# A change to a kernel

A Trainium2 kernel in raw Bass. Each change is traced through the code before it is run; then its result is given, and at the end why.

## The inputs

From the reference program:

~~~python
kernel_name = 'mk_flamingo_gated_d1_seqx_r4_9b02d5'
~~~

The reference program's inputs, by name, type and shape:

~~~text
x: float32 [1, 2048, 256]
ctx_1024: float32 [1, 1601, 256]
g_xattn: float32 [1]
g_ffn: float32 [1]
L0_xattn_ln_l_w: float32 [256]
L0_xattn_ln_l_b: float32 [256]
L0_xattn_ln_c_w: float32 [256]
L0_xattn_ln_c_b: float32 [256]
L0_xattn_Wq: float32 [256, 1024]
L0_xattn_Wkv: float32 [256, 2048]
L0_xattn_Wo: float32 [1024, 256]
L0_xattn_bo: float32 [256]
L0_ffn_w_gate: float32 [768, 256]
L0_ffn_w_up: float32 [768, 256]
L0_ffn_w_down: float32 [256, 768]
~~~

## The kernel

This version passes the check below. Parts that the changes do not touch are left out, as marked.

~~~python
from contextlib import ExitStack
import concourse.bass as bass
from concourse import mybir
ALU = mybir.AluOpType
ACT = mybir.ActivationFunctionType
AX_X = mybir.AxisListType.X
F32 = mybir.dt.float32
F32R = mybir.dt.float32r
I16 = mybir.dt.int16
I32 = mybir.dt.int32
U16T = mybir.dt.uint16
P = 128
N, S, DM = 2048, 1601, 256
H, DH = 16, 64
FF = 768
QB = 32
KT = DM // P
PAIRS = H // 2
NB = 512
NBS = N // NB
NT = N // P
ST = -(-S // P)
SLAST = S - (ST - 1) * P
SB = -(-S // NB)
LN3 = ST + NT
SEGS = PAIRS * NBS
WQ0 = SEGS // 2 - 2
ORDER = [(t // NBS, t % NBS) for t in range(SEGS - 2 * NBS)]
# ... lines 29 to 31 left out
DENS = [(t, t + 1) for t in range(0, WT0 - 1, 2)] + [(t,) for t in range(WT0 - 1, SEGS - 1)]
E_BUFS = 6
EPS = 1e-5
CLIP = 11.0
EXP_LO, EXP_HI = 1.6701700790245659e-05, 59874.14171519782
MAGIC = 12582912.0
QMAX = 32767.0
ROOT_MAGIC = 1597463007.0
NEWTON = 3
WMAX = 7.0
U16 = 65536.0
FT = FF // P
WBLK = FF // QB
FC = 2 * NB
FCH = FT * N // FC
def rows_of(st):
    return P if st < ST - 1 else SLAST
def cols_of(b):
    return min(NB, S - b * NB)
class Seg:
    def __init__(self, t0):
        self.t0 = t0
    def count(self, per_segment, c):
        return per_segment * self.t0 + c
    def next(self):
        return Seg(self.t0 + 1)
def first_of(p):
    return ORDER.index((p, 0))
def last_of(p):
    return ORDER.index((p, NBS - 1))
def kv_blocks(t):
    if t < SEGS - 2 * NBS:
        return [(t // NBS + 1, t % NBS)] if t else [(1, 0)]
    return {WT0 - 3: [(PAIRS - 1, 0)], WT0 - 2: [(PAIRS - 1, 1)], WT0 - 1: [(PAIRS - 1, 2), (PAIRS - 1, 3)]}.get(t, [])
def turn_of(t):
    return next((i for i, segs in enumerate(DENS) if t in segs), None)
def turn_in(t):
    return next((i for i, segs in enumerate(DENS) if segs[-1] == t - 1), None)
def rows_turned(i):
    return sum(2 * len(segs) for segs in DENS[:i])
def y_segments(t):
    if t <= WT0:
        return [t - 3] if t >= 3 else []
    return [t - 3, t - 2] if t == WT0 + 1 else [t - 2]
# ... lines 76 to 91 left out
def job_table():
    order = [("cT", b, k) for b in range(SB) for k in range(KT)]
    order += [("lT", 0, k) for k in range(KT)] + [("q", 0)]
    order += [("k", 0, b) for b in range(SB)] + [("v", 0, b) for b in range(SB)]
    for t in range(SEGS):
        order += [key for _, key in segment_jobs(t)]
    order += [("den", SEGS - 1)]
    return {key: n for n, key in enumerate(order)}
JOBS = job_table()
def bank_of(key):
    return JOBS[key] % 2
def place_of(key, seg):
    return JOBS[key] // 2
def attention_ffn(nc, x, ctx_rows, g_xattn, g_ffn, ln_l_w, ln_l_b, ln_c_w, ln_c_b,
                  Wq, Wkv, Wo, bo, w_gate, w_up, w_down, out):
    inv_rows = nc.dram_tensor("inv_rows", (4, NB), F32).ap()
    with ExitStack() as ctx:
        def sb(name, shape, dt=F32, stack=ctx):
            return stack.enter_context(nc.sbuf_tensor(name, shape, dt))
        def sem(name):
            return ctx.enter_context(nc.semaphore(name))
        xacc = sb("xacc", [P, NT, DM])
        z = sb("z", [P, NT, DM])
        ident = sb("ident", [P, P])
        ones = sb("ones", [P, P])
# ... lines 117 to 124 left out
        wdT = sb("wdT", [P, 2, FT, DM], F32R)
# ... lines 126 to 128 left out
        with ExitStack() as att:
# ... lines 130 to 142 left out
            wo_g = sb("wo_g", [P, 2, DM], stack=att)
            wdown1 = sb("wdown1", [P, FF], stack=att)
            wsc = sb("wsc", [P, 6, 3, WBLK], stack=att)
            e_flat = e_buf[:, :, :, :].rearrange("p a b n -> p (a b n)")
            crow = e_flat[:, 0:ST * DM].rearrange("p (t d) -> p t d", d=DM)
        with ExitStack() as ffn:
            fsc = sb("fsc", [P, 5, 4], stack=ffn)
            frow = sb("frow", [1, 5, 4], stack=ffn)
            pre = sb("pre", [1, 5], stack=ffn)
            gt = sb("gt", [P, FT, N], stack=ffn)
            with ExitStack() as first:
                hT = sb("hT", [P, 2, KT, N], F32R, stack=first)
                up = sb("up", [P, FT, N], stack=first)
            ui = sb("ui", [P, FT, N], I16, stack=ffn)
            sb("pad2", [P, (2 * KT * N - FT * N // 2)], stack=ffn)
            ohl = sb("ohl", [P, 2, 2, FT, DM], F32R, stack=ffn)
            oi = sb("oi", [P, 2, FT, DM], I16, stack=ffn)
# ... lines 160 to 162 left out
        gi = zf[:, 2 * FC:3 * FC].bitcast(I16).rearrange("p (a f n) -> p a f n", a=2, f=2)
        su = zf[:, 3 * FC:4 * FC].bitcast(U16T).rearrange("p (a f n) -> p a f n", a=2, f=2)
        wpiece = [zf[:, FF * n:FF * n + FF] for n in range(5)] + [wdown1[:, :]]
        psum = nc.psum_tensor("ps", [P, 8, NB], F32)
        ps = ctx.enter_context(psum)
# ... lines 168 to 182 left out
        summed = sem("summed")
        o_half, o_out = sem("o_half"), sem("o_out")
        den_landed, inv_done, inv_stored, inv_landed = sem("den_landed"), sem("inv_done"), sem("inv_stored"), sem("inv_landed")
        norm_done, last_norm = sem("norm_done"), sem("last_norm")
        y_last_ready, y_last_taken = sem("y_last_ready"), sem("y_last_taken")
        h_norm, h_root, h_top, hT_ready, h_int_a, h_int_v, h_high, h_low = sem("h_norm"), sem("h_root"), sem("h_top"), sem("hT_ready"), sem("h_int_a"), sem("h_int_v"), sem("h_high"), sem("h_low")
        col_ready, colT_ready, max_ready, bc_ready = sem("col_ready"), sem("colT_ready"), sem("max_ready"), sem("bc_ready")
        scale_done = sem("scale_done")
        f1_ready, f1_out = sem("f1_ready"), sem("f1_out")
        gi_done, sig_done, su_done = sem("gi_done"), sem("sig_done"), sem("su_done")
        gs_done, gq_done, ui_done, ui_pool, o_done = sem("gs_done"), sem("gq_done"), sem("ui_done"), sem("ui_pool"), sem("o_done")
        oi_done, o_high, o_low = sem("oi_done"), sem("o_high"), sem("o_low")
        f2_ready, f2_out, stored = sem("f2_ready"), sem("f2_out"), sem("stored")
        block = ctx.enter_context(nc.Block())
        def await_job(eng, key, seg=None):
            eng.wait_ge(job_ready[bank_of(key)], place_of(key, seg) + 1)
        def await_taken(eng, key, seg=None):
            eng.wait_ge(job_taken[bank_of(key)], place_of(key, seg) + 1)
        def await_all_taken(eng, keys, seg=None):
            for bank in range(2):
                mine = [key for key in keys if bank_of(key) == bank]
                if mine:
                    await_taken(eng, max(mine, key=JOBS.get), seg)
        def segments(eng, run):
            for t in range(SEGS):
                run(Seg(t))
        def chunk(a, e):
            f, b = 2 * (e // NBS), e % NBS
            return a[:, f:f + 2, b * NB:(b + 1) * NB]
        def h_piece(j):
            return hi16[:, j * NB:(j + 1) * NB]
        def f1_place(c):
            m, c = divmod(c, FT * NBS)
            return m, c // (2 * NBS) * 2 + c % 2, c // 2 % NBS
        def w_at(m, part, j):
            if m == 2:
                return wdT[:, part, :, :].rearrange("p f d -> p (f d)")[:, j * NB:(j + 1) * NB]
            return wgu[:, m, part, :, :].rearrange("p k f -> p (k f)")[:, j * NB:(j + 1) * NB]
        def await_ui(eng, e):
            eng.wait_ge((ui_pool, ui_done)[e % 2], e // 2 + 1)
        @block.sync
        def _(sp):
            for b in range(SB - 1):
                sp.dma_start(crow[:, 4 * b:4 * b + 4, :],
                             ctx_rows[0, b * NB:(b + 1) * NB, :].rearrange("(t p) d -> p t d", p=P)).then_inc(in_ctx[b], 16)
            sp.dma_start(crow[0:SLAST, ST - 1, :], ctx_rows[0, (ST - 1) * P:S, :]).then_inc(in_ctx[SB - 1], 16)
            def load_x(b):
                sp.dma_start(xacc[:, 4 * b:4 * b + 4, :],
                             x[0, b * NB:(b + 1) * NB, :].rearrange("(t p) d -> p t d", p=P)).then_inc(in_x[b], 16)
            load_x(0)
            for n, a in enumerate((ln_l_w, ln_l_b, ln_c_w, ln_c_b)):
                sp.dma_start(cols[:, n, :], a.rearrange("(k p) -> p k", k=KT), allow_slow_non_contiguous=True).then_inc(in_small, 16)
            for n, a in enumerate((g_xattn, g_ffn)):
                sp.dma_start(gates[:, n:n + 1], a.rearrange("(a n) -> a n", a=1).to_broadcast([P, 1])).then_inc(in_small, 16)
            sp.dma_start(bo_t[:, :], bo.rearrange("(a n) -> a n", a=1).to_broadcast([P, DM])).then_inc(in_small, 16)
            def load_pair(p, parity):
                for n, (w, at) in enumerate(((Wq, 0), (Wkv, 0), (Wkv, H * DH))):
                    sp.dma_start(wst[:, parity, n, :, :],
                                 w[:, bass.ds(P * p + at, P)].rearrange("(k q) n -> q k n", q=P)).then_inc(w_loaded[parity], 16)
                sp.dma_start(wo_raw[:, parity, :], Wo[bass.ds(P * p, P), :]).then_inc(w_loaded[parity], 16)
            load_pair(0, 0)
            for b in range(1, NBS):
                load_x(b)
            load_pair(1, 1)
            def load_ffn_weights():
                await_taken(sp, ("lT", NBS - 1, 1))
                for n, w in enumerate((w_gate, w_up)):
                    sp.dma_start(zf[:, n * FT * DM:(n + 1) * FT * DM].rearrange("p (t d) -> p t d", d=DM),
                                 w.rearrange("(t p) d -> p t d", p=P)).then_inc(in_w, 16)
                for n in range(KT):
                    sp.dma_start(wpiece[4 + n], w_down[P * n:P * n + P, :]).then_inc(in_w, 16)
            def turn_denominator(i):
                segs = DENS[i]
                await_taken(sp, ("den", segs[0]))
                if i:
                    sp.wait_ge(inv_done, i)
                rows = 2 * len(segs)
                for c in range(rows):
                    sp.dma_start(den_spread[QB * c:QB * c + QB, :],
                                 den_row[QB * c:QB * c + 1, :].rearrange("a (p e) -> a p e", p=QB)).then_inc(den_landed, 16)
                sp.wait_ge(inv_done, i + 1)
                sp.dma_start(inv_rows[0:rows, :].rearrange("c (p e) -> (c p) e", p=QB), inv_spread[0:QB * rows, :]).then_inc(inv_stored, 16)
                sp.wait_ge(inv_stored, 16 * (i + 1))
                for j in range(len(segs)):
                    for h in range(2):
                        sp.dma_start(rden[DH * h:DH * h + DH, j, :],
                                     inv_rows[2 * j + h:2 * j + h + 1, :].to_broadcast([DH, NB])).then_inc(inv_landed, 16)
            def run(seg):
                if seg.t0 == NBS:
                    load_ffn_weights()
                if seg.t0 % NBS == NBS - 1 and seg.t0 < SEGS - 2 * NBS:
                    p = (seg.t0 + 5) // NBS
                    await_taken(sp, ("q", seg.t0), seg)
                    sp.wait_ge(wo_scaled, p - 1)
                    load_pair(p, p % 2)
                if turn_in(seg.t0) is not None:
                    turn_denominator(turn_in(seg.t0))
            segments(sp, run)
            for g in range(NT // 2):
                sp.wait_ge(f2_out, g + 1)
                sp.dma_start(out[0, 2 * g * P:(2 * g + 2) * P, :].rearrange("(t p) d -> p t d", p=P),
                             z[:, 2 * g:2 * g + 2, :]).then_inc(stored, 16)
            sp.wait_ge(stored, 16 * (NT // 2))
        @block.gpsimd
        def _(pool):
            pool.memset(ident[:, :], 0.0).then_inc(ident_zero, 1)
            pool.wait_ge(ident_zero, 1)
            pool.affine_select(out=ident[:, :], in_=ident[:, :], compare_op=ALU.not_equal, fill=1.0, base=0,
                               pattern=[[-1, P]], channel_multiplier=1).then_inc(ident_done, 1)
            pool.wait_ge(tanh_done, 1)
            pool.wait_ge(in_small, 16 * 7)
            pool.tensor_scalar(bo_t[:, :], bo_t[:, :], tg[:, 0:1], None, ALU.mult).then_inc(bias_scaled, 1)
            pool.wait_ge(bias_scaled, 1)
            pool.wait_ge(lat_root, 1)
            for t in range(4, NT):
                n = ST + t
                pool.tensor_scalar(z[:, t, :], xacc[:, t, :], lnt[:, 1, n:n + 1], lnt[:, 3, n:n + 1],
                                   ALU.mult, ALU.add).then_inc(lat_pool, 1)
            pool.wait_ge(lat_norm, 4)
            pool.wait_ge(lat_pool, NT - 4)
            def run(seg):
                t0 = seg.t0
                p, b = ORDER[t0]
                if b == 0:
                    pool.wait_ge(w_loaded[p % 2], (p // 2 + 1) * 64)
                    if p >= 2:
                        await_job(pool, ("y", last_of(p - 2), 1), seg)
                    pool.tensor_tensor(wo_g[:, p % 2, :], wo_raw[:, p % 2, :], tg[:, 0:1].to_broadcast([P, DM]),
                                       ALU.mult).then_inc(wo_scaled, 1)
            segments(pool, run)
            for e in range(FCH):
                pool.wait_ge(sig_done, e + 1)
                if e >= 2:
                    pool.wait_ge(gs_done, e - 1)
                pool.tensor_scalar(su[:, e % 2, :, :], sg[:, e % 2, :, :], U16, 1.0, ALU.mult, ALU.mult).then_inc(su_done, 1)
            pool.wait_ge(scale_done, 3)
            for e in range(0, FCH, 2):
                pool.tensor_scalar(chunk(ui, e), chunk(up, e), fsc[:, 2, 2:3], 1.0, ALU.mult, ALU.mult).then_inc(ui_pool, 1)
        @block.scalar
        def _(act):
            act.wait_ge(in_small, 16 * 7)
            nc.scalar.activation(tg[:, :], gates[:, :], ACT.Tanh).then_inc(tanh_done, 1)
            def take_T(key, dst, n, w):
                k = key[2]
                await_job(act, key)
                nc.scalar.activation(dst[:, k, key[1] * NB:key[1] * NB + w], ps_m[:, bank_of(key), 0:w], ACT.Identity,
                                     bias=cols[:, n + 1, k:k + 1], scale=cols[:, n, k:k + 1]).then_inc(job_taken[bank_of(key)], 1)
            def q_take(seg, t):
                key = ("q", t)
                await_job(act, key, seg)
                nc.scalar.copy(qb[:, t % 2, :], ps_m[:, bank_of(key), :]).then_inc(job_taken[bank_of(key)], 1)
            def k_take(seg, p, b):
                key, w = ("k", p, b), cols_of(b)
                await_job(act, key, seg)
                nc.scalar.copy(kb[p % 2][:, b * NB:b * NB + w], ps_m[:, bank_of(key), 0:w]).then_inc(job_taken[bank_of(key)], 1)
            def v_take(seg, p, b):
                key = ("v", p, b)
                await_job(act, key, seg)
                if b < SB - 1:
                    nc.scalar.copy(vb[:, p % 2, 4 * b:4 * b + 4, :],
                                   ps_m[:, bank_of(key), :].rearrange("p (t n) -> p t n", n=P)).then_inc(job_taken[bank_of(key)], 1)
                else:
                    if p < 2:
                        act.wait_ge(padded, 3)
                    nc.scalar.copy(vb[0:SLAST, p % 2, ST - 1, :], ps_m[0:SLAST, bank_of(key), 0:P]).then_inc(job_taken[bank_of(key)], 1)
            for b in range(SB):
                for k in range(KT):
# ... lines 350 to 357 left out
            def w_take(m, j):
                key = ("wT", m, j)
                await_job(act, key)
                nc.scalar.copy(w_at(m, 0, j), ps_m[:, bank_of(key), :]).then_inc(w_high, 1)
            def den_take(seg, i):
                key = ("den", DENS[i][0])
                await_job(act, key, seg)
                if i:
                    act.wait_ge(den_landed, 16 * rows_turned(i))
                nc.scalar.copy(den_row[:, :], ps_m[:, bank_of(key), :]).then_inc(job_taken[bank_of(key)], 1)
            def h_normalise(t):
                n = LN3 + t
                nc.scalar.activation(z[:, t, :], xacc[:, t, :], ACT.Identity,
                                     bias=lnt[:, 3, n:n + 1], scale=lnt[:, 1, n:n + 1]).then_inc(h_norm, 1)
            def half_out(seg, t):
                act.wait_ge(pv_done, Seg(t).count(ST, ST))
                if t >= 3:
                    await_job(act, ("y", t - 3, 1), seg)
                nc.scalar.copy(oT[:, t % 3, :], ps_o[:, 0, :]).then_inc(o_half, 1)
            def run(seg):
                t0 = seg.t0
                for st in range(ST):
# ... lines 380 to 386 left out
                    nc.scalar.activation(e_buf[:, g % E_BUFS, :, :], sc[:, g % 2, :, :], ACT.Exp,
                                         scale=float(DH) ** -0.5).then_inc(exp_done, 1)
                    if st == 1 and t0 >= 1:
                        half_out(seg, t0 - 1)
# ... lines 391 to 418 left out
                            h_normalise(n)
            segments(act, run)
            half_out(Seg(SEGS), SEGS - 1)
            act.wait_ge(h_root, 3)
            for n in range(NT - NBS, NT - NBS + 2):
                h_normalise(n)
            act.wait_ge(scale_done, 1)
            for j in range(KT * NBS):
                k, b = j % KT, j // KT
                if k == 0:
                    act.wait_ge(hT_ready, max(j, 6) + 1)
                    nc.scalar.activation(h_piece(j), ps[:, j, :], ACT.Copy, scale=fsc[:, 0, 2:3]).then_inc(h_int_a, 1)
                act.wait_ge((h_int_a, h_int_v)[k], b + 1)
                nc.scalar.copy(hT[:, 0, k, b * NB:(b + 1) * NB], h_piece(j)).then_inc(h_high, 1)
            half = FT * NBS
            def f1_take(c):
                m, f, b = f1_place(c)
                act.wait_ge(f1_ready, c + 1)
                nc.scalar.copy((gt, up)[m][:, f, b * NB:(b + 1) * NB], ps[:, c % 7, :]).then_inc(f1_out, 1)
            for c in range(half):
                f1_take(c)
            for e in range(FCH):
                f1_take(half + 2 * e)
                f1_take(half + 2 * e + 1)
                if e == 0:
                    act.wait_ge(scale_done, 2)
                    act.wait_ge(h_low, KT * NBS)
                if e >= 2:
                    act.wait_ge(su_done, e - 1)
                    act.wait_ge(gs_done, e - 1)
                nc.scalar.activation(gi[:, e % 2, :, :], chunk(gt, e), ACT.Copy, scale=fsc[:, 1, 2:3]).then_inc(gi_done, 1)
                act.wait_ge(gi_done, e + 1)
                nc.scalar.activation(sg[:, e % 2, :, :], gi[:, e % 2, :, :], ACT.Sigmoid, scale=fsc[:, 1, 1:2]).then_inc(sig_done, 1)
            act.wait_ge(scale_done, 3)
            for e in range(FCH):
                if e >= 2:
                    act.wait_ge(o_done, e - 1)
                nc.scalar.activation(gi[:, e % 2, :, :], chunk(gt, e), ACT.Copy, scale=fsc[:, 3, 2:3]).then_inc(gq_done, 1)
                if e % 2:
                    nc.scalar.activation(chunk(ui, e), chunk(up, e), ACT.Copy, scale=fsc[:, 2, 2:3]).then_inc(ui_done, 1)
            for g in range(NT // 2):
                act.wait_ge(oi_done, g + 1)
                if g >= 2:
                    act.wait_ge(f2_ready, g - 1)
                nc.scalar.copy(ohl[:, g % 2, 0, :, :], oi[:, g % 2, :, :]).then_inc(o_high, 1)
        @block.vector
        def _(dve):
            chain = [0]
            def link(ins):
                chain[0] += 1
                ins.then_inc(dve_chain, 1)
                dve.wait_ge(dve_chain, chain[0])
            def moments(at, src, ready=None):
                for n, a in enumerate(src):
                    if ready and n in ready:
                        dve.wait_ge(ready[n], 16)
                    ins = dve.bn_stats(stats[0:a.shape[0], at + n, :], a)
                link(ins)
                for n, a in enumerate(src):
                    ins = dve.bn_aggr(mv[0:a.shape[0], at + n, :], stats[0:a.shape[0], at + n, :])
                link(ins)
            def inverse_root(*spans):
                for first, end, c1, c0 in spans:
                    ins = dve.tensor_scalar(lnt[:, 0, first:end], mv[:, first:end, 1], c1, c0, ALU.mult, ALU.add)
                link(ins)
                a, y, u = (lnt[:, j, spans[0][0]:spans[-1][1]] for j in range(3))
                link(dve.tensor_scalar(y.bitcast(I32), a.bitcast(I32), 1, None, ALU.logical_shift_right))
                link(dve.tensor_scalar(y.bitcast(I32), y.bitcast(I32), -1.0, ROOT_MAGIC, ALU.mult, ALU.add))
                for _ in range(NEWTON):
                    link(dve.tensor_tensor(u, y, y, ALU.mult))
                    link(dve.scalar_tensor_tensor(out=u, in0=u, scalar=-0.5, in1=a, op0=ALU.mult, op1=ALU.mult))
                    link(dve.scalar_tensor_tensor(out=y, in0=u, scalar=1.5, in1=y, op0=ALU.add, op1=ALU.mult))
            def normalise(at, src, dst, done):
                for n, (a, b) in enumerate(zip(src, dst)):
                    r = a.shape[0]
                    dve.tensor_scalar(b, a, mv[0:r, at + n, 0:1], lnt[0:r, 1, at + n:at + n + 1],
                                      ALU.subtract, ALU.mult).then_inc(done, 1)
            def top(dst, src):
                return dve.tensor_reduce(dst, src, AX_X, ALU.max, apply_absolute_value=True)
            def root_step(first, end, k):
                dve.wait_ge(dve_chain, chain[0])
                a, y, u, m = (lnt[:, j, first:end] for j in range(4))
# ... lines 501 to 518 left out
            def rows_of_block(b):
                return [xacc[:, t, :] for t in range(4 * b, 4 * b + 4)]
            def h_tops(b):
                dve.wait_ge(h_norm, 4 * b + 4)
                top(fst[:, 0, 2 * b:2 * b + 2],
                    z[:, 4 * b:4 * b + 4, :].rearrange("p (a t) d -> p a (t d)", a=2)).then_inc(h_top, 1)
# ... lines 525 to 557 left out
            def w_scales(w):
                blocks = wpiece[w].rearrange("p (n e) -> p n e", e=QB)
                dve.wait_ge(in_w, 64)
                link(top(wsc[:, w, 0, :], blocks))
                link(dve.tensor_scalar(wsc[:, w, 1, :], wsc[:, w, 0, :], 1.0 / WMAX, 1e-12, ALU.mult, ALU.max))
                dve.reciprocal(wsc[:, w, 2, :], wsc[:, w, 1, :]).then_inc(w_inverse, 1)
            def w_integers(w):
                dve.wait_ge(w_scaled, w + 1)
                dve.tensor_scalar(wpiece[w], wpiece[w], MAGIC, MAGIC, ALU.add, ALU.subtract).then_inc(w_round, 1)
            def w_low(m, j):
                key = ("wT", m, j)
                dve.wait_ge(w_high, 3 * m + j + 1)
                dve.tensor_tensor(w_at(m, 1, j), ps_m[:, bank_of(key), :], w_at(m, 0, j).bitcast(F32),
                                  ALU.subtract).then_inc(job_taken[bank_of(key)], 1)
            def w_multiply(w, row, ready, done):
                blocks = wpiece[w].rearrange("p (n e) -> p n e", e=QB)
                dve.wait_ge(ready, w + 1)
                dve.tensor_tensor(blocks, blocks, wsc[:, w, row, :].unsqueeze(2).to_broadcast([P, WBLK, QB]),
                                  ALU.mult).then_inc(done, 1)
            def add_e(seg, st):
                t0, r = seg.t0, rows_of(st)
                if st == 1:
                    a = e_buf[:, (ST * t0) % E_BUFS, :, :]
                else:
                    a = acc[0:r, t0 % 3, :, :]
                    dve.wait_ge(summed, seg.count(ST - 1, st - 1))
                dve.wait_ge(clip_done, seg.count(ST, st + 1))
                dve.tensor_tensor(acc[0:r, t0 % 3, :, :], a, e_buf[0:r, (ST * t0 + st) % E_BUFS, :, :],
                                  ALU.add).then_inc(summed, 1)
            def add_bias(b):
                dve.wait_ge(bias_scaled, 1)
                dve.wait_ge(lat_pool, NT - 4)
                rows = xacc[:, 4 * b:4 * b + 4, :]
                dve.tensor_tensor(rows, rows, bo_t[:, :].unsqueeze(1).to_broadcast([P, 4, DM]), ALU.add).then_inc(bias_added, 1)
            def invert_spread(i):
                dve.wait_ge(den_landed, 16 * rows_turned(i + 1))
                rows = 2 * QB * len(DENS[i])
                dve.reciprocal(inv_spread[0:rows, :], den_spread[0:rows, :]).then_inc(inv_done, 1)
            def scale_out(seg, t):
                i = turn_of(t)
                dve.wait_ge(inv_landed, 16 * rows_turned(i + 1))
                dve.wait_ge(o_out, Seg(t).count(1, 1))
                dve.tensor_tensor(oT[:, t % 3, :], oT[:, t % 3, :], rden[:, DENS[i].index(t), :], ALU.mult).then_inc(norm_done, 1)
            def join_out(seg, t):
                s = Seg(t)
                dve.wait_ge(o_half, s.count(1, 1))
                dve.tensor_tensor(oT[:, t % 3, :], ps_o[:, 1, :], oT[:, t % 3, :], ALU.add).then_inc(o_out, 1)
            def add_y(seg, t, half):
                key = ("y", t, half)
                n0 = 4 * ORDER[t][1] + 2 * half
                await_job(dve, key, seg)
                if t < NBS:
                    dve.wait_ge(bias_added, NBS)
                dst = xacc[:, n0:n0 + 2, :]
                dve.tensor_tensor(dst, ps_m[:, bank_of(key), :].rearrange("p (t d) -> p t d", d=DM), dst,
                                  ALU.add).then_inc(job_taken[bank_of(key)], 1)
            def run(seg):
                t0 = seg.t0
                for st in range(ST):
                    dve.wait_ge(exp_done, seg.count(ST, st + 1))
                    tile = e_buf[:, (ST * t0 + st) % E_BUFS, :, :]
                    dve.tensor_scalar(tile, tile, EXP_LO, EXP_HI, ALU.max, ALU.min).then_inc(clip_done, 1)
                    norm_piece(t0, st, 0)
                    if st >= 2:
# ... lines 622 to 667 left out
            for half in range(2):
                dst = xacc[:, n + 2 * half:n + 2 * half + 2, :]
                dve.wait_ge(y_last_ready, half + 1)
                dve.tensor_tensor(dst, ps_s[:, half, :].rearrange("p (t d) -> p t d", d=DM), dst, ALU.add).then_inc(y_last_taken, 1)
                dve.wait_ge(y_last_taken, half + 1)
                moments(at + 2 * half, [xacc[:, n + 2 * half, :], xacc[:, n + 2 * half + 1, :]])
            for k in range(4 + 3 * NEWTON):
                root_step(at, at + NBS, k)
            normalise(at + 2, [xacc[:, n + 2, :], xacc[:, n + 3, :]], [z[:, n + 2, :], z[:, n + 3, :]], h_norm)
            h_tops(NBS - 1)
            def scale_of(n, w, pieces, turn):
                top(fsc[:, n:n + w, 0], fst[:, n:n + w, 0:pieces]).then_inc(col_ready, 1)
                dve.wait_ge(colT_ready, turn + 1)
                real, row = pre[:, n:n + w], [frow[:, n:n + w, j] for j in range(4)]
                link(top(row[0], ps[0:1, 7, 0:P * w].rearrange("p (w q) -> p w q", q=P)))
                link(dve.scalar_tensor_tensor(out=row[1], in0=row[0], scalar=1.0 / QMAX, in1=real, op0=ALU.mult, op1=ALU.mult))
                link(dve.tensor_scalar(row[2], row[1], 1e-12, None, ALU.max))
                link(dve.reciprocal(row[3], row[2]))
                dve.tensor_tensor(row[3], row[3], real, ALU.mult).then_inc(max_ready, 1)
                dve.wait_ge(bc_ready, turn + 1)
                dve.tensor_copy(fsc[:, n:n + w, 1:3], ps[:, 7, 0:2 * w].rearrange("p (w q) -> p w q", q=2)).then_inc(scale_done, 1)
                dve.wait_ge(scale_done, turn + 1)
            dve.memset(pre[:, :], 1.0).then_inc(h_top, 1)
            dve.wait_ge(h_top, NBS + 1)
            scale_of(0, 1, 2 * NBS, 0)
            link(dve.tensor_scalar(pre[:, 1:3], pre[:, 1:3], frow[:, 0, 2:3], None, ALU.mult))
            def h_integers(j):
                dve.wait_ge(hT_ready, max(j, 6) + 1)
                dve.tensor_scalar(h_piece(j), ps[:, j, :], fsc[:, 0, 2:3], None, ALU.mult).then_inc(h_int_v, 1)
            h_integers(1)
            for j in range(KT * NBS):
                k, b = j % KT, j // KT
# ... lines 700 to 705 left out
            def f1_top(m, e):
                dve.wait_ge(f1_out, pieces * m + 2 * e + 2)
                return top(fst[:, 1 + m, 2 * e:2 * e + 2], chunk((gt, up)[m], e))
            for e in range(FCH):
                ins = f1_top(0, e)
            link(ins)
            scale_of(1, 1, pieces, 1)
            link(dve.tensor_scalar(pre[:, 3:4], frow[:, 1, 2:3], 1.0 / U16, None, ALU.mult))
            for e in range(FCH):
                up_top = f1_top(1, e)
                if e == FCH - 1:
                    link(up_top)
                dve.wait_ge(su_done, e + 1)
                dve.tensor_tensor(chunk(gt, e), gi[:, e % 2, :, :], su[:, e % 2, :, :], ALU.mult).then_inc(gs_done, 1)
                if e >= 1:
                    dve.wait_ge(gs_done, e)
                    top(fst[:, 3, 2 * e - 2:2 * e], chunk(gt, e - 1))
            dve.wait_ge(gs_done, FCH)
            link(top(fst[:, 3, pieces - 2:pieces], chunk(gt, FCH - 1)))
            scale_of(2, 2, pieces, 2)
            link(dve.tensor_tensor(pre[:, 4:5], frow[:, 3, 2:3], frow[:, 2, 2:3], ALU.mult))
            for e in range(FCH):
                dve.wait_ge(gq_done, e + 1)
                await_ui(dve, e)
                dve.tensor_tensor(chunk(gt, e), gi[:, e % 2, :, :], chunk(ui, e), ALU.mult).then_inc(o_done, 1)
                if e >= 1:
                    dve.wait_ge(o_done, e)
                    top(fst[:, 4, 2 * e - 2:2 * e], chunk(gt, e - 1))
            dve.wait_ge(o_done, FCH)
            link(top(fst[:, 4, pieces - 2:pieces], chunk(gt, FCH - 1)))
            scale_of(4, 1, pieces, 3)
            link(dve.tensor_tensor(fsc[:, 4, 3:4], fsc[:, 4, 1:2], tg[:, 1:2], ALU.mult))
            def out_integers(g):
                if g >= 2:
                    dve.wait_ge(o_high, g - 1)
                    dve.wait_ge(o_low, g - 1)
                dve.tensor_scalar(oi[:, g % 2, :, :], gt[:, :, DM * g:DM * g + DM], fsc[:, 4, 2:3], None,
                                  ALU.mult).then_inc(oi_done, 1)
            def out_low(g):
                dve.wait_ge(o_high, g + 1)
                dve.wait_ge(oi_done, g + 1)
                dve.tensor_tensor(ohl[:, g % 2, 1, :, :], oi[:, g % 2, :, :], ohl[:, g % 2, 0, :, :].bitcast(F32),
                                  ALU.subtract).then_inc(o_low, 1)
            def result(g):
                dve.wait_ge(f2_ready, g + 1)
                dve.scalar_tensor_tensor(out=z[:, 2 * g:2 * g + 2, :], in0=ps[:, g % 4, :].rearrange("p (t d) -> p t d", d=DM),
                                         scalar=fsc[:, 4, 3:4], in1=xacc[:, 2 * g:2 * g + 2, :],
                                         op0=ALU.mult, op1=ALU.add).then_inc(f2_out, 1)
            out_integers(0)
            for g in range(NT // 2):
                if g + 1 < NT // 2:
                    out_integers(g + 1)
                out_low(g)
                if g >= 2:
                    result(g - 2)
            result(NT // 2 - 2)
            result(NT // 2 - 1)
        @block.tensor
        def _(pe):
            def bank_free(key, seg=None):
                n = place_of(key, seg)
                if JOBS[key] >= 2:
                    pe.wait_ge(job_taken[bank_of(key)], n)
                return ps_m[:, bank_of(key), :]
            def transposes(key, tiles):
                bank = bank_free(key)
                for i, (r, src) in enumerate(tiles):
                    ins = pe.transpose(bank[:, P * i:P * i + r], src, ident[0:r, 0:r])
                ins.then_inc(job_ready[bank_of(key)], 1)
            def q_job(seg, t, at):
                bank = bank_free(("q", t), seg)
                pe.wait_ge(w_loaded[at[0]], at[1])
                b = ORDER[t][1]
                if t < NBS:
                    await_all_taken(pe, [("lT", b, k) for k in range(KT)])
                for k in range(KT):
                    ins = pe.matmul(bank, wst[:, at[0], 0, k, :], latT[:, k, b * NB:(b + 1) * NB], start=(k == 0), stop=(k == KT - 1))
                ins.then_inc(job_ready[bank_of(("q", t))], 1)
            def k_job(seg, p, b, at):
                key, w = ("k", p, b), cols_of(b)
                bank = bank_free(key, seg)
                pe.wait_ge(w_loaded[at[0]], at[1])
                for k in range(KT):
                    ins = pe.matmul(bank[:, 0:w], wst[:, at[0], 1, k, :], ctxT[:, k, b * NB:b * NB + w], start=(k == 0), stop=(k == KT - 1))
                ins.then_inc(job_ready[bank_of(key)], 1)
            def v_job(seg, p, b, at):
                key = ("v", p, b)
                bank = bank_free(key, seg)
                for i, st in enumerate(range(4 * b, min(4 * b + 4, ST))):
                    r = rows_of(st)
                    for k in range(KT):
                        ins = pe.matmul(bank[0:r, P * i:P * i + P], ctxT[:, k, P * st:P * st + r], wst[:, at[0], 2, k, :],
                                        start=(k == 0), stop=(k == KT - 1))
                ins.then_inc(job_ready[bank_of(key)], 1)
            def den_job(seg, segs):
                bank = bank_free(("den", segs[0]), seg)
                pe.wait_ge(summed, Seg(segs[-1]).count(ST - 1, ST - 1))
                for j, t in enumerate(segs):
                    for h in range(2):
                        at = QB * (2 * j + h)
                        ins = pe.matmul(bank[at:at + QB, :], ones[:, 0:QB], acc[:, t % 3, h, :], start=True, stop=True)
                ins.then_inc(job_ready[bank_of(("den", segs[0]))], 1)
            def den_last():
                t = SEGS - 1
                bank = bank_free(("den", t))
                pe.wait_ge(summed, Seg(t).count(ST - 1, ST - 1))
                for h in range(2):
                    ins = pe.matmul(bank[DH * h:DH * h + DH, :], ones[:, 0:DH], acc[:, t % 3, h, :], start=True, stop=True)
                ins.then_inc(job_ready[bank_of(("den", t))], 1)
# ... lines 815 to 837 left out
            def loaded(p, seg):
                v = 64 * (p // 2 + 1)
                return p % 2, v
# ... lines 841 to 878 left out
            def lat_transpose(b, k):
                if b == 0:
                    pe.wait_ge(lat_norm, 4)
                else:
                    pe.wait_ge(lat_pool, 4 * b)
                transposes(("lT", b, k), [(P, z[:, 4 * b + i, P * k:P * k + P]) for i in range(4)])
# ... lines 885 to 938 left out
            y_last(SEGS - 1, 1)
            def spread_max(n, w, turn):
                if turn:
                    pe.wait_ge(scale_done, turn)
                pe.wait_ge(col_ready, turn + 1)
                for j in range(w):
                    ins = pe.transpose(ps[0:1, 7, P * j:P * j + P], fsc[:, n + j, 0:1], ident[:, :])
                ins.then_inc(colT_ready, 1)
            def spread_scale(n, w, turn):
                pe.wait_ge(max_ready, turn + 1)
                pe.matmul(ps[:, 7, 0:2 * w], ones[0:1, :], frow[:, n:n + w, 2:4], start=True, stop=True).then_inc(bc_ready, 1)
            def split(out_ap, lhs, rhs, first, last):
                for n, (i, j) in enumerate(((0, 0), (0, 1), (1, 0))):
                    ins = pe.matmul(out_ap, lhs(i), rhs(j), start=(first and n == 0), stop=(last and n == 2))
                return ins
            pe.wait_ge(y_last_taken, 2)
            for j in range(KT * NBS):
                k, b = j % KT, j // KT
                if j == KT * NBS - 1:
                    spread_max(0, 1, 0)
                    spread_scale(0, 1, 0)
                    pe.wait_ge(scale_done, 1)
                pe.wait_ge(h_norm, 4 * b + 4)
                for i in range(4):
                    ins = pe.transpose(ps[:, j, P * i:P * i + P], z[:, 4 * b + i, P * k:P * k + P], ident[:, :])
                ins.then_inc(hT_ready, 1)
            half = FT * NBS
            for c in range(2 * half):
# ... lines 967 to 973 left out
                for k in range(KT):
                    ins = split(ps[:, c % 7, :], lambda i: wgu[:, m, i, k, P * f:P * f + P],
                                lambda j: hT[:, j, k, b * NB:(b + 1) * NB], k == 0, k == KT - 1)
                ins.then_inc(f1_ready, 1)
                if c == half + 1:
                    spread_max(1, 1, 1)
                if c == half + 2:
                    spread_scale(1, 1, 1)
            for turn, n, w in ((2, 2, 2), (3, 4, 1)):
                spread_max(n, w, turn)
                spread_scale(n, w, turn)
            for g in range(NT // 2):
                pe.wait_ge(o_low, g + 1)
                if g >= 4:
                    pe.wait_ge(f2_out, g - 3)
                for m in range(2):
                    for f in range(FT):
                        ins = split(ps[:, g % 4, DM * m:DM * m + DM], lambda i: ohl[:, g % 2, i, f, P * m:P * m + P],
                                    lambda j: wdT[:, j, f, :], f == 0, f == FT - 1)
                ins.then_inc(f2_ready, 1)
_INS = ['x', 'ctx_1024', 'g_xattn', 'g_ffn', 'L0_xattn_ln_l_w', 'L0_xattn_ln_l_b', 'L0_xattn_ln_c_w', 'L0_xattn_ln_c_b',
        'L0_xattn_Wq', 'L0_xattn_Wkv', 'L0_xattn_Wo', 'L0_xattn_bo', 'L0_ffn_w_gate', 'L0_ffn_w_up', 'L0_ffn_w_down']
def kernel(**inputs):
    import numpy as _np
    import concourse.bacc as _bacc
# ... lines 999 to 1002 left out
    for name in _INS:
        a = _np.ascontiguousarray(inputs[name])
        arrays[f"in_{name}_dram"] = a
        args.append(nc.dram_tensor(f"in_{name}_dram", a.shape, _mybir.dt.from_np(a.dtype), kind="ExternalInput").ap())
    args.append(nc.dram_tensor("out_0_dram", (1, N, DM), F32, kind="ExternalOutput").ap())
# ... lines 1008 to 1011 left out
~~~

## The check

Each version is built for the chip and then run in the instruction-level simulator with its race detector on. The run must end, and the outputs must be finite and agree with the reference within bounds. A version can fail by a data race, a semaphore race, a deadlock, NaN or inf, wrong values, a read of memory that it has not written, or a refusal by the build. The simulator fills memory that was never written with NaN and refuses most reads of bytes that still belong to an earlier tile.

## Change 1, to the kernel above

~~~diff
--- before.py
+++ after.py
@@ -44,6 +44,7 @@
 WBLK = FF // QB
 FC = 2 * NB
 FCH = FT * N // FC
+GROUPS = NT // 2
 def rows_of(st):
     return P if st < ST - 1 else SLAST
 def cols_of(b):
@@ -147,8 +148,9 @@
             crow = e_flat[:, 0:ST * DM].rearrange("p (t d) -> p t d", d=DM)
         with ExitStack() as ffn:
             fsc = sb("fsc", [P, 5, 4], stack=ffn)
-            frow = sb("frow", [1, 5, 4], stack=ffn)
-            pre = sb("pre", [1, 5], stack=ffn)
+            fmax = sb("fmax", [P, 5, 2], stack=ffn)
+            pre = sb("pre", [P, 5], stack=ffn)
+            warm = sb("warm", [P, 1], stack=ffn)
             gt = sb("gt", [P, FT, N], stack=ffn)
             with ExitStack() as first:
                 hT = sb("hT", [P, 2, KT, N], F32R, stack=first)
@@ -186,7 +188,7 @@
         norm_done, last_norm = sem("norm_done"), sem("last_norm")
         y_last_ready, y_last_taken = sem("y_last_ready"), sem("y_last_taken")
         h_norm, h_root, h_top, hT_ready, h_int_a, h_int_v, h_high, h_low = sem("h_norm"), sem("h_root"), sem("h_top"), sem("hT_ready"), sem("h_int_a"), sem("h_int_v"), sem("h_high"), sem("h_low")
-        col_ready, colT_ready, max_ready, bc_ready = sem("col_ready"), sem("colT_ready"), sem("max_ready"), sem("bc_ready")
+        col_ready, spread_ready = sem("col_ready"), sem("spread_ready")
         scale_done = sem("scale_done")
         f1_ready, f1_out = sem("f1_ready"), sem("f1_out")
         gi_done, sig_done, su_done = sem("gi_done"), sem("sig_done"), sem("su_done")
@@ -219,7 +221,10 @@
                 return wdT[:, part, :, :].rearrange("p f d -> p (f d)")[:, j * NB:(j + 1) * NB]
             return wgu[:, m, part, :, :].rearrange("p k f -> p (k f)")[:, j * NB:(j + 1) * NB]
         def await_ui(eng, e):
-            eng.wait_ge((ui_pool, ui_done)[e % 2], e // 2 + 1)
+            if e < 2:
+                eng.wait_ge(ui_pool, e + 1)
+            else:
+                eng.wait_ge(ui_done, e - 1)
         @block.sync
         def _(sp):
             for b in range(SB - 1):
@@ -278,11 +283,12 @@
                 if turn_in(seg.t0) is not None:
                     turn_denominator(turn_in(seg.t0))
             segments(sp, run)
-            for g in range(NT // 2):
-                sp.wait_ge(f2_out, g + 1)
-                sp.dma_start(out[0, 2 * g * P:(2 * g + 2) * P, :].rearrange("(t p) d -> p t d", p=P),
-                             z[:, 2 * g:2 * g + 2, :]).then_inc(stored, 16)
-            sp.wait_ge(stored, 16 * (NT // 2))
+            for g in range(GROUPS):
+                for t, w in ([(2 * g, 2)] if g < GROUPS - 1 else [(2 * g, 1), (2 * g + 1, 1)]):
+                    sp.wait_ge(f2_out, t - g + 1)
+                    sp.dma_start(out[0, t * P:(t + w) * P, :].rearrange("(t p) d -> p t d", p=P),
+                                 z[:, t:t + w, :]).then_inc(stored, 16)
+            sp.wait_ge(stored, 16 * (GROUPS + 1))
         @block.gpsimd
         def _(pool):
             pool.memset(ident[:, :], 0.0).then_inc(ident_zero, 1)
@@ -316,7 +322,7 @@
                     pool.wait_ge(gs_done, e - 1)
                 pool.tensor_scalar(su[:, e % 2, :, :], sg[:, e % 2, :, :], U16, 1.0, ALU.mult, ALU.mult).then_inc(su_done, 1)
             pool.wait_ge(scale_done, 3)
-            for e in range(0, FCH, 2):
+            for e in range(2):
                 pool.tensor_scalar(chunk(ui, e), chunk(up, e), fsc[:, 2, 2:3], 1.0, ALU.mult, ALU.mult).then_inc(ui_pool, 1)
         @block.scalar
         def _(act):
@@ -422,6 +428,7 @@
             act.wait_ge(h_root, 3)
             for n in range(NT - NBS, NT - NBS + 2):
                 h_normalise(n)
+            nc.scalar.activation(warm[:, :], ones[:, 0:1], ACT.Sigmoid)
             act.wait_ge(scale_done, 1)
             for j in range(KT * NBS):
                 k, b = j % KT, j // KT
@@ -446,18 +453,21 @@
                 if e >= 2:
                     act.wait_ge(su_done, e - 1)
                     act.wait_ge(gs_done, e - 1)
-                nc.scalar.activation(gi[:, e % 2, :, :], chunk(gt, e), ACT.Copy, scale=fsc[:, 1, 2:3]).then_inc(gi_done, 1)
+                if e:
+                    nc.scalar.activation(gi[:, e % 2, :, :], chunk(gt, e), ACT.Copy, scale=fsc[:, 1, 2:3]).then_inc(gi_done, 1)
                 act.wait_ge(gi_done, e + 1)
                 nc.scalar.activation(sg[:, e % 2, :, :], gi[:, e % 2, :, :], ACT.Sigmoid, scale=fsc[:, 1, 1:2]).then_inc(sig_done, 1)
             act.wait_ge(scale_done, 3)
             for e in range(FCH):
                 if e >= 2:
+                    nc.scalar.activation(chunk(ui, e), chunk(up, e), ACT.Copy, scale=fsc[:, 2, 2:3]).then_inc(ui_done, 1)
                     act.wait_ge(o_done, e - 1)
                 nc.scalar.activation(gi[:, e % 2, :, :], chunk(gt, e), ACT.Copy, scale=fsc[:, 3, 2:3]).then_inc(gq_done, 1)
-                if e % 2:
-                    nc.scalar.activation(chunk(ui, e), chunk(up, e), ACT.Copy, scale=fsc[:, 2, 2:3]).then_inc(ui_done, 1)
-            for g in range(NT // 2):
-                act.wait_ge(oi_done, g + 1)
+            for m in range(2):
+                act.wait_ge(oi_done, m + 1)
+                nc.scalar.copy(ohl[:, 0, 0, :, P * m:P * m + P], oi[:, 0, :, P * m:P * m + P]).then_inc(o_high, 1)
+            for g in range(1, GROUPS):
+                act.wait_ge(oi_done, g + 2)
                 if g >= 2:
                     act.wait_ge(f2_ready, g - 1)
                 nc.scalar.copy(ohl[:, g % 2, 0, :, :], oi[:, g % 2, :, :]).then_inc(o_high, 1)
@@ -677,20 +687,19 @@
             h_tops(NBS - 1)
             def scale_of(n, w, pieces, turn):
                 top(fsc[:, n:n + w, 0], fst[:, n:n + w, 0:pieces]).then_inc(col_ready, 1)
-                dve.wait_ge(colT_ready, turn + 1)
-                real, row = pre[:, n:n + w], [frow[:, n:n + w, j] for j in range(4)]
-                link(top(row[0], ps[0:1, 7, 0:P * w].rearrange("p (w q) -> p w q", q=P)))
-                link(dve.scalar_tensor_tensor(out=row[1], in0=row[0], scalar=1.0 / QMAX, in1=real, op0=ALU.mult, op1=ALU.mult))
-                link(dve.tensor_scalar(row[2], row[1], 1e-12, None, ALU.max))
-                link(dve.reciprocal(row[3], row[2]))
-                dve.tensor_tensor(row[3], row[3], real, ALU.mult).then_inc(max_ready, 1)
-                dve.wait_ge(bc_ready, turn + 1)
-                dve.tensor_copy(fsc[:, n:n + w, 1:3], ps[:, 7, 0:2 * w].rearrange("p (w q) -> p w q", q=2)).then_inc(scale_done, 1)
+                dve.wait_ge(spread_ready, turn + 1)
+                real, most, raw = pre[:, n:n + w], fmax[:, n:n + w, 0], fmax[:, n:n + w, 1]
+                scale, inverse = fsc[:, n:n + w, 1], fsc[:, n:n + w, 2]
+                link(top(most, ps[:, 7, 0:P * w].rearrange("p (w q) -> p w q", q=P)))
+                link(dve.scalar_tensor_tensor(out=raw, in0=most, scalar=1.0 / QMAX, in1=real, op0=ALU.mult, op1=ALU.mult))
+                link(dve.tensor_scalar(scale, raw, 1e-12, None, ALU.max))
+                link(dve.reciprocal(inverse, scale))
+                dve.tensor_tensor(inverse, inverse, real, ALU.mult).then_inc(scale_done, 1)
                 dve.wait_ge(scale_done, turn + 1)
             dve.memset(pre[:, :], 1.0).then_inc(h_top, 1)
             dve.wait_ge(h_top, NBS + 1)
             scale_of(0, 1, 2 * NBS, 0)
-            link(dve.tensor_scalar(pre[:, 1:3], pre[:, 1:3], frow[:, 0, 2:3], None, ALU.mult))
+            link(dve.tensor_scalar(pre[:, 1:3], pre[:, 1:3], fsc[:, 0, 1:2], None, ALU.mult))
             def h_integers(j):
                 dve.wait_ge(hT_ready, max(j, 6) + 1)
                 dve.tensor_scalar(h_piece(j), ps[:, j, :], fsc[:, 0, 2:3], None, ALU.mult).then_inc(h_int_v, 1)
@@ -710,7 +719,8 @@
                 ins = f1_top(0, e)
             link(ins)
             scale_of(1, 1, pieces, 1)
-            link(dve.tensor_scalar(pre[:, 3:4], frow[:, 1, 2:3], 1.0 / U16, None, ALU.mult))
+            link(dve.tensor_scalar(pre[:, 3:4], fsc[:, 1, 1:2], 1.0 / U16, None, ALU.mult))
+            dve.tensor_scalar(gi[:, 0, :, :], chunk(gt, 0), fsc[:, 1, 2:3], None, ALU.mult).then_inc(gi_done, 1)
             for e in range(FCH):
                 up_top = f1_top(1, e)
                 if e == FCH - 1:
@@ -723,7 +733,7 @@
             dve.wait_ge(gs_done, FCH)
             link(top(fst[:, 3, pieces - 2:pieces], chunk(gt, FCH - 1)))
             scale_of(2, 2, pieces, 2)
-            link(dve.tensor_tensor(pre[:, 4:5], frow[:, 3, 2:3], frow[:, 2, 2:3], ALU.mult))
+            link(dve.tensor_tensor(pre[:, 4:5], fsc[:, 3, 1:2], fsc[:, 2, 1:2], ALU.mult))
             for e in range(FCH):
                 dve.wait_ge(gq_done, e + 1)
                 await_ui(dve, e)
@@ -735,15 +745,15 @@
             link(top(fst[:, 4, pieces - 2:pieces], chunk(gt, FCH - 1)))
             scale_of(4, 1, pieces, 3)
             link(dve.tensor_tensor(fsc[:, 4, 3:4], fsc[:, 4, 1:2], tg[:, 1:2], ALU.mult))
-            def out_integers(g):
+            def out_integers(g, r0=0, r1=DM):
                 if g >= 2:
-                    dve.wait_ge(o_high, g - 1)
+                    dve.wait_ge(o_high, g)
                     dve.wait_ge(o_low, g - 1)
-                dve.tensor_scalar(oi[:, g % 2, :, :], gt[:, :, DM * g:DM * g + DM], fsc[:, 4, 2:3], None,
+                dve.tensor_scalar(oi[:, g % 2, :, r0:r1], gt[:, :, DM * g + r0:DM * g + r1], fsc[:, 4, 2:3], None,
                                   ALU.mult).then_inc(oi_done, 1)
             def out_low(g):
-                dve.wait_ge(o_high, g + 1)
-                dve.wait_ge(oi_done, g + 1)
+                dve.wait_ge(o_high, g + 2)
+                dve.wait_ge(oi_done, g + 2)
                 dve.tensor_tensor(ohl[:, g % 2, 1, :, :], oi[:, g % 2, :, :], ohl[:, g % 2, 0, :, :].bitcast(F32),
                                   ALU.subtract).then_inc(o_low, 1)
             def result(g):
@@ -751,15 +761,22 @@
                 dve.scalar_tensor_tensor(out=z[:, 2 * g:2 * g + 2, :], in0=ps[:, g % 4, :].rearrange("p (t d) -> p t d", d=DM),
                                          scalar=fsc[:, 4, 3:4], in1=xacc[:, 2 * g:2 * g + 2, :],
                                          op0=ALU.mult, op1=ALU.add).then_inc(f2_out, 1)
-            out_integers(0)
-            for g in range(NT // 2):
-                if g + 1 < NT // 2:
+            def last_result(m):
+                g = GROUPS - 1
+                dve.wait_ge(f2_ready, g + 1 + m)
+                dve.scalar_tensor_tensor(out=z[:, 2 * g + m, :], in0=ps[:, (g + m) % 4, 0:DM], scalar=fsc[:, 4, 3:4],
+                                         in1=xacc[:, 2 * g + m, :], op0=ALU.mult, op1=ALU.add).then_inc(f2_out, 1)
+            for m in range(2):
+                out_integers(0, P * m, P * m + P)
+            for g in range(GROUPS):
+                if g + 1 < GROUPS:
                     out_integers(g + 1)
                 out_low(g)
                 if g >= 2:
                     result(g - 2)
-            result(NT // 2 - 2)
-            result(NT // 2 - 1)
+            result(GROUPS - 2)
+            last_result(0)
+            last_result(1)
         @block.tensor
         def _(pe):
             def bank_free(key, seg=None):
@@ -942,11 +959,9 @@
                     pe.wait_ge(scale_done, turn)
                 pe.wait_ge(col_ready, turn + 1)
                 for j in range(w):
-                    ins = pe.transpose(ps[0:1, 7, P * j:P * j + P], fsc[:, n + j, 0:1], ident[:, :])
-                ins.then_inc(colT_ready, 1)
-            def spread_scale(n, w, turn):
-                pe.wait_ge(max_ready, turn + 1)
-                pe.matmul(ps[:, 7, 0:2 * w], ones[0:1, :], frow[:, n:n + w, 2:4], start=True, stop=True).then_inc(bc_ready, 1)
+                    ins = pe.matmul(ps[:, 7, P * j:P * j + P], fsc[:, n + j, 0:1].to_broadcast([P, P]), ident[:, :],
+                                    start=True, stop=True)
+                ins.then_inc(spread_ready, 1)
             def split(out_ap, lhs, rhs, first, last):
                 for n, (i, j) in enumerate(((0, 0), (0, 1), (1, 0))):
                     ins = pe.matmul(out_ap, lhs(i), rhs(j), start=(first and n == 0), stop=(last and n == 2))
@@ -956,7 +971,6 @@
                 k, b = j % KT, j // KT
                 if j == KT * NBS - 1:
                     spread_max(0, 1, 0)
-                    spread_scale(0, 1, 0)
                     pe.wait_ge(scale_done, 1)
                 pe.wait_ge(h_norm, 4 * b + 4)
                 for i in range(4):
@@ -977,19 +991,37 @@
                 ins.then_inc(f1_ready, 1)
                 if c == half + 1:
                     spread_max(1, 1, 1)
-                if c == half + 2:
-                    spread_scale(1, 1, 1)
             for turn, n, w in ((2, 2, 2), (3, 4, 1)):
                 spread_max(n, w, turn)
-                spread_scale(n, w, turn)
-            for g in range(NT // 2):
-                pe.wait_ge(o_low, g + 1)
+            def down(out_ap, g, m, i, weights, first, last):
+                for f in range(FT):
+                    for n, j in enumerate(weights):
+                        ins = pe.matmul(out_ap, ohl[:, g % 2, i, f, P * m:P * m + P], wdT[:, j, f, :],
+                                        start=(first and f == 0 and n == 0), stop=(last and f == FT - 1 and n == len(weights) - 1))
+                return ins
+            for g in range(GROUPS):
+                bank = [ps[:, g % 4, DM * m:DM * m + DM] for m in range(2)]
                 if g >= 4:
                     pe.wait_ge(f2_out, g - 3)
+                if g == 0:
+                    for m in range(2):
+                        pe.wait_ge(o_high, m + 1)
+                        down(bank[m], g, m, 0, (0, 1), m == 0, False)
+                    pe.wait_ge(o_low, 1)
+                    for m in range(2):
+                        ins = down(bank[m], g, m, 1, (0,), False, m == 1)
+                    ins.then_inc(f2_ready, 1)
+                    continue
+                pe.wait_ge(o_low, g + 1)
+                if g == GROUPS - 1:
+                    bank[1] = ps[:, (g + 1) % 4, 0:DM]
                 for m in range(2):
-                    for f in range(FT):
-                        ins = split(ps[:, g % 4, DM * m:DM * m + DM], lambda i: ohl[:, g % 2, i, f, P * m:P * m + P],
-                                    lambda j: wdT[:, j, f, :], f == 0, f == FT - 1)
+                    if g == GROUPS - 1 and m == 1:
+                        pe.wait_ge(f2_out, g - 2)
+                    down(bank[m], g, m, 0, (0, 1), True, False)
+                    ins = down(bank[m], g, m, 1, (0,), False, True)
+                    if g == GROUPS - 1 and m == 0:
+                        ins.then_inc(f2_ready, 1)
                 ins.then_inc(f2_ready, 1)
 _INS = ['x', 'ctx_1024', 'g_xattn', 'g_ffn', 'L0_xattn_ln_l_w', 'L0_xattn_ln_l_b', 'L0_xattn_ln_c_w', 'L0_xattn_ln_c_b',
         'L0_xattn_Wq', 'L0_xattn_Wkv', 'L0_xattn_Wo', 'L0_xattn_bo', 'L0_ffn_w_gate', 'L0_ffn_w_up', 'L0_ffn_w_down']
~~~

### Trace

1. Hunks in order.
- `GROUPS = 8`.
- `frow` goes; `fmax [P,5,2]`, `pre [P,5]` and `warm [P,1]` arrive in the `ffn` stack.
- `colT_ready`, `max_ready`, `bc_ready` become `spread_ready`.
- `await_ui`: chunks 0 and 1 from Pool, 2 to 11 from ACT.
- SP stores group 7 as two one-tile DMAs; the total becomes 16*9.
- Pool makes `ui` chunks 0 and 1.
- ACT: `warm` sigmoid; `gi` chunk 0 leaves; `ui` copies for e>=2; group 0 of `ohl` in two halves.
- DVE: scales computed on all partitions; `gi` chunk 0; new `oi`/`o_high` counts; `last_result`.
- PE: broadcast matmul into bank 7; `spread_scale` gone; new `down` loop, with group 7 in banks 3 and 0.

2. Small `ffn` tensors. Old bytes per partition: 80+80+20=180. New: 80+40+20+4=144. No growth. `gt` and later tensors keep 4-byte alignment. `ui` (24576 B) plus `pad2` (2048*4=8192 B) still equals `hT` (32768 B), so `ohl` and `oi` still lie on `up`.

3. Is `warm` written while old `att` bytes are in use? ACT issues it after `act.wait_ge(h_root, 3)`. The printed DVE tail runs `root_step` on `at:at+NBS` only after both `y_last_taken` steps, and those follow PE's last projections, so PE, SP and Pool have finished with attention storage. The later DVE `normalise` reads `lnt` and `mv`; their declarations, like those of `att` (lines 130 to 142) and the body of `root_step`, are left out, so whether they could lie under `warm` is not visible. `ones` was filled before PE used it for denominators that ACT consumed. Nothing reads `warm`. No fault shown; a small residue remains.

4. Does the broadcast matmul compute the same thing? Stationary is `fsc[:, n+j, 0:1].to_broadcast([P, P])`, moving is `ident`: out[m,q] = sum over p of fsc[p]*ident[p,q] = fsc[q], on every m. Both are fp32 in SBUF, output 128 columns of fp32 in bank 7. A later-dimension step of 0 is an ordinary free-dim step. For w=2, columns 0:128 and 128:256 both use `start=True`; by the Trainium skill on PSUM the second start clears bits, not data, and nothing accumulates there. Values are right.

5. Bank 7 ordering. Turn 0: PE has passed `pe.wait_ge(y_last_taken, 2)`; then `pe.wait_ge(scale_done, 1)` precedes the j=7 transposes into bank 7. DVE reads bank 7 in the first `link(top(most, ...))`, which precedes its `scale_done` increment. Turn 1: `col_ready` 2 follows DVE's work on `h_piece(7)`, and turns 1 to 3 wait `scale_done` 1, 2, 3. f1 uses `c % 7`, banks 0 to 6. Closed for turns 2 and 3 by `if turn: pe.wait_ge(scale_done, turn)`, and for turn 1 by `col_ready` 2.

6. Scale meaning. `scale` is column 1 = max(raw,1e-12); `inverse` is column 2 = real/scale. Formerly `frow` columns 2:4 were copied to columns 1:3, the same values. Each dependent step is linked, and `pre` updates take `fsc[:, 0, 1:2]` and the like as [P,1] pointers, on all 128 partitions. The `pre` memset covers all before `h_top` NBS+1. Closed.

7. Can PE and DVE block over turn 1? DVE needs `spread_ready` 2, issued at c=25. ACT takes c=0..23, then 24 and 25, then waits `scale_done` 2. PE reaches c=25 needing only earlier takes, as far as printed lines show. DVE's 12 `f1_top(0, e)` need `f1_out` 24. No cycle.

8. `gi` chunk 0 on DVE. It reads `chunk(gt, 0)` after `f1_out` 24 and `fsc[:, 1, 2:3]` after `scale_done` 2. The target lies in `zf`, over old `z` data that PE transposed: `h_integers(7)` waits `hT_ready` 8. If `hi16` lies there (its line is left out), the f1 results that DVE waited for come after the h stage, and ACT's high copies precede DVE's subtraction. int16 output from DVE is the form `h_integers` already uses. Closed by `dve.wait_ge(f1_out, ...)`.

9. Is `gi_done` a semaphore race with two producers? ACT at e=0 waits 1, and ACT has not yet incremented, so only DVE's increment meets it. ACT's first increment, at e=1, is issued after that wait; the wait for 2 needs both. e=11 waits 12 = 1+11. The slot reuse at e=2 waits `su_done` 1 and `gs_done` 1. Ordered.

10. `ui`. Pool: `ui_pool` 1, 2 for e=0, 1. ACT at e=2 copies chunk 2, count 1; DVE at e=2 waits 1; at e=11 waits 10, the total. ACT at e=2 blocks on `o_done` 1, which needs `gq_done` 1 and `ui_pool` 1 only. `ui` lies on `hT`, whose PE reads precede `scale_done` 3. `oi` and `ohl` lie on `up`: DVE has waited all of `ui_pool` and `ui_done` before `oi`, so every read of `up` has ended.

11. Group counts. `oi_done`: halves of group 0 give 1, 2; group g gives g+2. `o_high` likewise. `out_integers(2)` waits `o_high` 2 and `o_low` 1, group 0 complete; `out_integers(7)` waits 7 and 6, group 5 complete (5+2, 5+1). `out_low(7)` waits 9 and 9. ACT at g=7 waits `f2_ready` 6, group 5. The halves touch disjoint columns 0:128 and 128:256 of `oi` and `ohl`, so PE's read of half 0 does not meet ACT's write of half 1.

12. PE group 0: does omitting `start` for m=1 add stale data? m=0, f=0, n=0 starts and clears bank 0's bits for all 128 partitions. The m=1 columns 256:512 then find clear bits and overwrite at (f=0, n=0), and add afterwards. The low passes add to both. The Trainium skill gives exactly this idiom: start only on the first matmul issued in the bank, disjoint columns. A second start here would have destroyed m=0's bits before its low pass; the code avoids it with `m == 0`. `stop` on m=0 is never set, but the skill says that flag has no observable effect on hardware. `f2_ready` is attached to the last matmul, which completes in order.

13. Groups 1 to 6: each half finishes its high and low passes before the next half's start. Group 4 waits `f2_out` 1, freeing bank 0. Group 7: m=0 in bank 3 after `f2_out` 4 (group 3); m=1 in bank 0 after `f2_out` 5 (group 4). DVE issues `result(4)` in loop g=6, before needing group 7, so no deadlock. `f2_ready` reaches 7 after group 6, then 8 and 9; `last_result(m)` waits 8+m and reads bank (7+m)%4 = 3, 0, columns 0:256. PE writes bank 0 while DVE reads bank 3: different banks.

14. SP: g=0 waits 1, g=6 waits 7, t=14 waits 8, t=15 waits 9. `stored` totals 7+2=9 DMAs, 144. Rows 14*128 and 15*128, one tile each, match `z[:, t:t+1, :]`.

15. Weighing: no count, bank or value disagreement appeared. The riskiest new access is group 0's m=1 accumulation without its own start, closed by `m == 0` clearing all of bank 0 first. The residue is what `warm` overlies in the omitted declarations, and any omitted use of a removed name. The forecast is a pass.

Verdict before the run: it passes the check (chance of passing: 84 in 100).

### Result

The version passed the check. It also gave the right result on a Trainium2 chip.

## Why change 1 passed

A near version produced NaN or inf:

~~~text
NonfiniteError: z has 309 nan elements, 0.9429931640625%
~~~

From that version to this one:

~~~diff
--- before.py
+++ after.py
@@ -286,5 +286,5 @@
             for g in range(GROUPS):
                 for t, w in ([(2 * g, 2)] if g < GROUPS - 1 else [(2 * g, 1), (2 * g + 1, 1)]):
-                    sp.wait_ge(f2_out, min(g, t - g) + 1)
+                    sp.wait_ge(f2_out, t - g + 1)
                     sp.dma_start(out[0, t * P:(t + w) * P, :].rearrange("(t p) d -> p t d", p=P),
                                  z[:, t:t + w, :]).then_inc(stored, 16)
~~~

The change is easiest to break at the last stores. DVE raises `f2_out` once for each of `result(0)` to `result(6)`, then once each in `last_result(0)` and `last_result(1)`: nine in all. `sp.wait_ge(f2_out, t - g + 1)` gives 7 at t=12, 8 at t=14 and 9 at t=15, so each half of group 7 leaves only after its own write.

The near version's `min(g, t - g) + 1` gives 8 for t=14 and 8 again for t=15. The last DMA may then read `z[:, 15:16, :]` before `last_result(1)` has written it.

The message fits. One tile is 128*256 = 32768 elements, and 309/32768 = 0.00942993, the printed percentage. Tile 15 covers elements 3840 to 4095 of a `z` row. If `zf` is `z` flattened (its line is left out), that is inside `zf[:, 3 * FC:4 * FC]`, where `su` left uint16 data. Pairs of those read as fp32 can be NaN patterns, which is the likely source.

The deciding rule comes from the code: the DMA must wait until the instruction that writes its source is known complete, here by that instruction's own increment. The skill's page on DMA adds that semaphore waits happen on the issuing sequencer before dispatch, so nothing later holds the read back.

The trace in hindsight. The forecast was right. Step 14 decided it: "t=14 waits 8, t=15 waits 9", against step 13's group and bank counts; recounted, `f2_out` ends at 7+2 = 9 and `stored` at 9*16 = 144. Step 15 ranked the group 0 accumulation as riskiest; step 12's reason for that holds, while the near version broke at the store wait of step 14.

One detail of step 6 is false, without effect on the verdict: only the `pre[:, 1:3]` update takes its `fsc` operand as a [P,1] pointer, while the updates of `pre[:, 3:4]` and `pre[:, 4:5]` read theirs as tensor inputs. Step 3 rested on the left-out `att` declarations and `root_step`, step 5 on DVE's left-out h-stage lines, step 7 on the left-out start of the f1 loop, and step 8 on the unseen place of `hi16`. The simulator's pass settles the doubt about `warm` and removed names for the checker, and the chip run gave the right result too.

To carry over. When the last group's result is split into more increments than earlier groups, recount each consumer's wait at the last trips, and check that the final DMA waits for the final writer's own increment.
